# A change to a kernel

A Trainium2 kernel in raw Bass. Each change is traced through the code before it is run; then its result is given, and at the end why.

## The inputs

From the reference program:

~~~python
kernel_name = 'mk_flamingo_gated_d2_seqx_r8_c0b0f7'
~~~

The reference program's inputs, by name, type and shape:

~~~text
x: float32 [64, 64, 256]
ctx_512: float32 [64, 64, 64]
g_xattn: float32 [2]
g_ffn: float32 [2]
L0_ffn_gate_w: float32 [64, 256]
L0_ffn_gu_w: float32 [64, 128, 256]
L0_ffn_dp_w: float32 [64, 256, 64]
L0_ffn_sh_gate_w: float32 [64, 256]
L0_ffn_sh_up_w: float32 [64, 256]
L0_ffn_sh_down_w: float32 [256, 64]
L0_ffn_sh_gate1_w: float32 [1, 256]
L1_xattn_Wc: float32 [256, 256]
L1_xattn_bc: float32 [256]
L1_ffn_w_fc: float32 [1024, 256]
L1_ffn_w_proj: float32 [256, 1024]
~~~

## The kernel

This version passes the check below. Parts that the changes do not touch are left out, as marked.

~~~python
import numpy as np
import concourse.bass as bass
from concourse import mybir
ALU = mybir.AluOpType
ACT = mybir.ActivationFunctionType
AX = mybir.AxisListType
F32 = mybir.dt.float32
F16 = mybir.dt.float16
BF16 = mybir.dt.bfloat16
I32 = mybir.dt.int32
RMAX = bass.bass_isa.ReduceOp.max
P = 128
B, S, H = 64, 64, 256
# ... lines 14 to 16 left out
E, I = 64, 64
NPAIR = E // 2
CH = 512
NCH = B * S // CH
# ... lines 21 to 50 left out
FLOOR = 1.5 * 2.0 ** 14
# ... lines 52 to 57 left out
NX = 4
# ... lines 59 to 145 left out
def chunks(eng, body):
    body(0, False, True)
    with eng.Fori(1, NCH - 1) as c:
        body(c, True, True)
    body(NCH - 1, True, False)
# ... lines 151 to 158 left out
def flamingo_block(nc, x_in, ctx, ctxT, gates, consts, wpairs, wsmall, wshdown, wc_in, bc_in, wfc_in, wproj_in, out):
# ... lines 160 to 174 left out
    AM, HM, FS = sb("AM", [P, NT]), sb("HM", [P, NCH * NF // FGRP]), sb("FS", [P, 24])
# ... lines 176 to 293 left out
    CX = [arena[:, n * 2 * CH:(n + 1) * 2 * CH] for n in range(NX)]
    UX = [arena[:, n * 2 * CH:(n + 1) * 2 * CH] for n in range(NX, 2 * NX)]
# ... lines 296 to 383 left out
    fnames = ("one", "tp_ready", "xf_ready", "am_done", "amx", "ams", "abs_ready", "c_done", "sx_ready", "u_done", "x8_ready",
              "wam", "was", "wabs", "wc_done", "wu_done", "w8_ready", "hm_done",
              "hr", "fs", "h_ready", "r_ready", "hs_ready", "hc_done", "hu_done", "y_ready", "y_done")
    F = {n: sem("f_" + n) for n in fnames}
    with nc.Block() as block:
# ... lines 389 to 396 left out
        def _(sp):
# ... lines 398 to 496 left out
            with sp.Fori(0, NCH) as c:
# ... lines 498 to 501 left out
            for i in range(2):
                sp.wait_ge(stored[i], 16 * NCH)
        @block.gpsimd
        def _(pool):
# ... lines 506 to 519 left out
            def attention(layer, a):
                nk, d, npair, w, _, _ = attention_shape(layer)
                ones = cv(f"ones{layer}")
                if layer == 0:
                    pool.wait_ge(d_small, 16 * 4)
                else:
                    pool.wait_ge(M["ye"], NGG)
                    pool.wait_ge(M["ya"], NGG)
                    pool.memset(one_row, 1.0).then_inc(F["one"], 1)
                for j in range(2):
                    pool.memset(VD[j].rearrange("p b w -> p (b w)"), 0.0).then_inc(a["vd_set"], 1)
                pool.wait_ge(a["vd_set"], 2)
                for j in range(2):
                    for b in range(2):
                        pool.tensor_copy(VD[j][:, b, 0:npair * w].rearrange("p (n w) -> p n w", w=w)[:, :, C:w],
                                         ones.rearrange("p (n k) -> p n k", k=nk)).then_inc(a["vd_set"], 1)
                def step(t, j):
                    if layer == 1:
                        post, pre = inside(t - 2), inside(t + 4)
                        if post:
                            pool.wait_ge(LND["mv"], STAT_BASE[3] + t - 1)
                        if pre:
                            pool.wait_ge(LNA["mv"], STAT_BASE[2] + t + 5)
                        slots = slice(j, 3 + j, 2) if post and pre else slice(2 + j, 3 + j) if post else slice(j, j + 1)
                        if post or pre:
                            rstd(slots, mv, ve, rs, LND, t + 5, post + pre)
                    if layer == 0 and inside(t, 0, HT):
                        for n in (2 * t, 2 * t + 1):
                            pool.wait_ge(whi_done, 2 * n + 2)
                            pool.tensor_tensor(gu_view(n, SW), stage[n % 2][0].rearrange("p m e i -> p e m i"), gu_view(n, 0), ALU.subtract).then_inc(wlo_done, 1)
                            pool.wait_ge(wlo_done, 2 * n + 1)
                            stand_alone(pool, side_v)
                            pool.tensor_tensor(RW[I:P, 2 * n:2 * n + 2, KT * P:SW], stage[n % 2][1][I:P],
                                               RW[I:P, 2 * n:2 * n + 2, KT * P:SW], ALU.subtract).then_inc(wlo_done, 1)
                            pool.wait_ge(wlo_done, 2 * n + 2)
                            stand_alone(pool, side_v)
                    if layer == 0 and inside(t + 4, 0, HT):
                        pool.wait_ge(LNA["mv"], t + 5)
                        slot = (t + 4) % 4
                        deviations(*(v[:, slot:slot + 1, :] for v in (mv, ve, rs)), 1)
                if layer == 0:
                    for t in range(-4, HT + 1):
                        step(t, t % 2)
                else:
                    pool.wait_ge(LNA["mv"], STAT_BASE[2] + 1)
                    rstd(slice(0, 1), mv, ve, rs, LND, 1, 1)
                    for t in range(-3, LAST + 1):
                        for n in range(5 * (t + 3), min(5 * (t + 4), 8 * HT)):
                            gather(8 * HT + n)
                        step(t, t % 2)
            def gather(n):
                t, k = n // 8, n % 8
                if n >= NYA:
                    pool.wait_ge(d_ya[n % NYA], 16 * (n // NYA))
                if n >= 16:
                    pool.wait_ge(M["cb"], n - 15)
                pool.indirect_dma_start(MINE[t // HT][t % 2][:, k, :], None, ys[t // HT],
                                        bass.IndirectOffsetOnAxis(ap=idx[:, t, k:k + 1], axis=0)).then_inc(d_ya[n % NYA], 16)
            attention(0, A[0])
            for part in range(NHALF):
                for q in range(NB):
                    pool.wait_ge(LND["mv"], HT * part + QT * (q + 1))
                    pool.wait_ge(LNA["rs"], HT * (2 * part + 1) + QT * q)
                    deviations(row_mr[q], ve, row_mr[q][:, :, 1:2], QT)
                for t in range(HT * part, HT * (part + 1)):
                    b, i = t // QT, t % QT
                    if t == QT:
                        pool.wait_ge(LNA["mv"], NT)
                        deviations(own_mr, ver_own, own_mr[:, :, 1:2], HT)
                    pool.wait_ge(R_["place"], place_at("index", b))
                    for n in range(t * 8, t * 8 + 8):
                        if n >= NSENT:
                            pool.wait_ge(sent[n % NSENT], 16 * (n // NSENT))
                        pool.indirect_dma_start(xs[part], bass.IndirectOffsetOnAxis(ap=at_row[part][:, t % HT, n % 8:n % 8 + 1], axis=0), ROW[b][:, i, :].bitcast(F32), None).then_inc(sent[n % NSENT], 16)
            for i in range(2):
                pool.wait_ge(d_ys[i], 16 * NG // 2)
            for n in range(8 * HT):
                gather(n)
            for i in range(2):
                pool.wait_ge(d_ys[i], 16 * NGG // 2)
# ... lines 600 to 605 stand in the diff
                pool.wait_ge(F["u_done"], c + 1)
                pool.tensor_tensor(X8[:, :, c * CH:(c + 1) * CH], ux.rearrange("p (k t) -> p k t", k=KT),
                                   cx.rearrange("p (k t) -> p k t", k=KT), ALU.subtract).then_inc(F["x8_ready"], 1)
        @block.scalar
        def _(act):
            def weight_magnitudes(n):
                act.wait_ge(F["was"], 4)
                if n >= 2:
                    act.wait_ge(F["w8_ready"], n - 1)
                src = (WF, WP)[n // 2][:, (n % 2) * 2 * CH:(n % 2 + 1) * 2 * CH]
                act.activation(CW8[n % 2], src, ACT.Abs, scale=FS[:, 18 + n // 2:19 + n // 2]).then_inc(F["wabs"], 1)
            act.wait_ge(d_small, 16 * 4)
            act.activation(tg[:, :], gate[:, :], ACT.Tanh).then_inc(tanh_done, 1)
            def high_keys(n):
                b0, b1 = PIECES[n]
                act.wait_ge(d_kt[min(n, 1)], 32)
                act.copy(KH[:, b0:b1, :].rearrange("p b t -> p (b t)"), KF[:, b0 * S:b1 * S]).then_inc(kt_hi, 1)
            high_keys(0)
            def attention(layer, a, part=0):
                nk, d, npair, w, nmx, nsc = attention_shape(layer)
                lo, hi = span(layer, part)
                within = lambda t: inside(t, lo, hi)
                def blocks(v, half):
                    at = v[half * S:(half + 1) * S, 0, half * d:(half + 1) * d]
                    return bass.AP(at.tensor, at.offset, [list(at.ap[0]), [4 * W0, 2], [w + 2 * d, npair], [1, d]])
                act.wait_ge(a["vd_set"], 6)
                if layer == 1:
                    act.wait_ge(d_ctx[0], 32 + 32)
                def exps(t, j, u):
                    n = t * 2 * nsc + u
                    back = 4 // (2 * nsc)
                    if past(t, back):
                        act.wait_ge(a["pv_ready"], t - back + 1)
                    act.wait_ge(a["sc_ready"], n + 1)
                    act.activation(EX[(u + (0 if nsc == 2 else 2 * j)) % 4], bank[4 + u % 2][:, :], ACT.Exp,
                                   scale=d ** -0.5).then_inc(a["ex_ready"], 1)
                def high_weights(n):
                    act.wait_ge(d_stage[n % 2], 48 * (n // 2 + 1))
                    act.copy(gu_view(n, 0), stage[n % 2][0].rearrange("p m e i -> p e m i")).then_inc(whi_done, 1)
                    act.copy(RW[:, 2 * n:2 * n + 2, KT * P:SW], stage[n % 2][1]).then_inc(whi_done, 1)
                def step(t, j):
                    if within(t):
                        for u in range(nsc):
                            exps(t, j, u)
                    if layer == 0 and part == 0 and within(t):
                        high_weights(2 * t)
                    if within(t):
                        for u in range(nsc, 2 * nsc):
                            exps(t, j, u)
                    if layer == 0 and part == 0 and within(t):
                        high_weights(2 * t + 1)
                    if within(t + 2):
                        if past(t, 0):
                            act.wait_ge(a["sc_ready"], (t + 1) * 2 * nsc)
                        act.wait_ge(a["t1_ready"], t + 3)
                        act.copy(Q1[j], bank[0][:, :].rearrange("p (g s) -> p g s", g=G)).then_inc(a["q_hi"], 1)
                    if within(t + 1):
                        act.wait_ge(a["t2_ready"], t + 2)
                        act.copy(Q2[1 - j][0:w], bank[1][0:w, :].rearrange("p (g s) -> p g s", g=G)).then_inc(a["q2_ready"], 1)
                    if layer == 1 and within(t - 1):
                        act.wait_ge(a["ont_ready"], t)
                        act.copy(ONT[1 - j], bank[7][:, 0:H].rearrange("p (k t) -> p k t", k=KT)).then_inc(a["onts_ready"], 1)
                    if within(t):
                        act.wait_ge(a["pv_ready"], t + 1)
                        if past(t, 1):
                            act.wait_ge(a["ot_ready"], t)
                        act.copy(PVS[0:w].rearrange("p g (b s) -> p g b s", b=2),
                                 bank[6][0:w, :].rearrange("p (b g s) -> p g b s", b=2, g=G)).then_inc(a["pvs_ready"], 1)
                    if within(t + 2):
                        if layer == 0 and t in (-2, 2, HT - 2):
                            act.wait_ge(d_ctx[t > 0], 64 if t > 2 else 32)
                        if layer == 1 and known(t) and t == 2:
                            act.wait_ge(d_ctx[1], 64 + 7 * 32)
                        if past(t, 0):
                            act.wait_ge(a["pv_ready"], t + 1)
                        for half in range(2):
                            act.copy(blocks(VD[j], half), V[half * S:(half + 1) * S, bass.ds((t + 2) * 2, 2), :]
                                     .rearrange("p b (n r) -> p b n r", r=2 * d)[:, :, :, half * d:(half + 1) * d]).then_inc(a["vd_ready"], 1)
                    if layer == 0 and known(t) and -1 <= t < 3:
                        high_keys(t + 2)
# ... lines 686 to 776 left out
            for c in range(NCH):
                if c >= NX:
                    act.wait_ge(F["x8_ready"], c - NX + 1)
                part = XF[:, :, c * CH:(c + 1) * CH]
                act.activation(CX[c % NX].rearrange("p (k t) -> p k t", k=KT), part, ACT.Abs, scale=FS[:, 17:18]).then_inc(F["abs_ready"], 1)
                if c >= 1:
                    act.activation(UX[c % NX].rearrange("p (k t) -> p k t", k=KT), part, ACT.Copy, scale=FS[:, 11:12]).then_inc(F["sx_ready"], 1)
            act.wait_ge(F["fs"], 1)
            def squares(c, j):
# ... lines 786 to 791 left out
                for f in range(NF):
                    if past(c, 1) or f >= 4:
                        act.wait_ge(F["hs_ready"], c * NF + f - 3)
                    act.wait_ge(F["h_ready"], NCH * NF // FGRP + c * NF + f + 1)
# ... lines 796 to 799 left out
            tiles(act, NCH, squares)
        @block.vector
        def _(dve):
# ... lines 803 to 839 left out
            def quantise(src, inv, cc, uu, n, kind):
                dve.wait_ge(F[{"w": "wabs", "": "abs_ready"}[kind]], n + 1)
                dve.tensor_scalar(cc, cc, FLOOR, None, ALU.max).then_inc(F[kind + "c_done"], 1)
                dve.wait_ge(F[kind + "c_done"], n + 1)
                dve.scalar_tensor_tensor(uu, src, inv, cc, ALU.mult, ALU.add).then_inc(F[kind + "u_done"], 1)
# ... lines 845 to 1164 left out
            for h in range(NHALF):
                dve.tensor_scalar(AB[0:E, h, :], tcv("tix")[0:E], offc[0:E, h:h + 1], None, ALU.is_ge).then_inc(R_["table"], 1)
            dve.wait_ge(R_["table"], 3 * NHALF + 7)
            dve.tensor_tensor(OH[0:E], AB[0:E], AT[0:E], ALU.subtract).then_inc(R_["table"], 1)
            dve.wait_ge(R_["est"], 3)
            for h in range(NHALF):
                dve.scalar_tensor_tensor(RO[0:1, h, :], bank[7][0:1, h * TILES:(h + 1) * TILES], -1.0, tcv("t128")[0:1], ALU.mult, ALU.add).then_inc(R_["table"], 1)
            est = bank[6][0:1, 0:NHALF * TILES].rearrange("p (h n) -> p h n", h=NHALF)
            dve.tensor_scalar(TAB[0:1, :, 0, :], est, float(E - 1), None, ALU.min).then_inc(R_["table"], 1)
            dve.wait_ge(R_["table"], 4 * NHALF + 9)
            dve.scalar_tensor_tensor(RO[0:1], est, float(RS), RO[0:1], ALU.mult, ALU.add).then_inc(R_["table"], 1)
            dve.wait_ge(R_["table"], 4 * NHALF + 10)
            dve.tensor_scalar(TAB[0:1, :, 1, :], RO[0:1], float(E * RS), None, ALU.min).then_inc(R_["table"], 1)
            for h in range(NHALF):
                own = P1[h]
                dve.scalar_tensor_tensor(own, OFF[:, h:h + 1, :].to_broadcast([P, HT, E]), float(P), own, ALU.mult, ALU.add).then_inc(R_["table"], 1)
            dve.wait_ge(R_["table"], 5 * NHALF + 11)
            for t in range(NT):
                dve.max(P8[:, t, :], P1[t // HT][:, t % HT, :]).then_inc(R_["table"], 1)
            dve.wait_ge(R_["table"], MAXED)
            dve.tensor_scalar(TILE_OF, P8, 1.0 / P, -0.5 - 0.5 / P, ALU.mult, ALU.add).then_inc(R_["table"], 1)
            dve.tensor_scalar(GROUP_OF, P8, 0.25 / P, -0.5 - 0.125 / P, ALU.mult, ALU.add).then_inc(R_["table"], 1)
            dve.wait_ge(R_["table"], MAXED + 1)
            dve.tensor_scalar(TILE_OF, TILE_OF, WHOLE, None, ALU.add).then_inc(R_["table"], 1)
            dve.wait_ge(R_["table"], MAXED + 2)
            dve.tensor_scalar(GROUP_OF, GROUP_OF, WHOLE, None, ALU.add).then_inc(R_["table"], 1)
            dve.wait_ge(R_["table"], MAXED + 3)
            dve.tensor_scalar(TILE_OF, TILE_OF, WHOLE, None, ALU.subtract).then_inc(R_["table"], 1)
            dve.wait_ge(R_["table"], MAXED + 4)
            dve.tensor_scalar(GROUP_OF, GROUP_OF, WHOLE, None, ALU.subtract).then_inc(R_["table"], 1)
            dve.wait_ge(R_["table"], MAXED + 5)
            dve.scalar_tensor_tensor(TILE_OF, TILE_OF, (1.0 - P * GT) / GT, P8, ALU.mult, ALU.add).then_inc(R_["table"], 1)
            dve.wait_ge(R_["table"], MAXED + 7)
            dve.scalar_tensor_tensor(GROUP_OF, GROUP_OF, P - 1.0, TILE_OF, ALU.mult, ALU.add).then_inc(R_["table"], 1)
            dve.wait_ge(R_["table"], MAXED + 8)
            dve.wait_ge(d_fill, FILLS)
            dve.tensor_scalar(idx[:, :, :], GROUP_OF, float(GT), -float(GT), ALU.mult, ALU.add).then_inc(R_["table"], 1)
            dve.wait_ge(R_["table"], TABLE_DONE)
            for j in range(2):
                dve.memset(IL[j][I:P], 0.0)
            def turned_rows(g):
                dve.wait_ge(R_["tp"], TURNS + 2 * g + 2)
                if g >= 2:
                    dve.wait_ge(M["gu"], (g - 1) * GT)
                dve.tensor_copy(XTP[g % 2][:, :, 2 * P:4 * P].rearrange("p n (i t) -> p n i t", i=2), tpb[1].rearrange("p i n t -> p n i t")).then_inc(M["xd"], 1)
            turned_rows(0)
            for g in range(NGG + 1):
                j = g % 2
                if g + 1 < NGG:
                    turned_rows(g + 1)
                add(3 * (g - FIRST_ADD), 8 * HT)
                if g < NGG:
                    dve.wait_ge(M["sl"], g + 1)
                    if g >= 2:
                        dve.wait_ge(M["ih"], g - 1)
                        dve.wait_ge(M["il"], g - 1)
                    dve.tensor_tensor(IN[j], gub[j][I:P, :], SL[j], ALU.mult).then_inc(M["in"], 1)
                add(3 * (g - FIRST_ADD) + 1, 8 * HT)
                if g >= 1:
                    i = g - 1
                    dve.wait_ge(M["dn"], i + 1)
                    if i >= 2:
                        dve.wait_ge(d_ys[i % 2], 16 * (i // 2))
                    dve.tensor_copy(YS[i % 2][:, 0:2, :], yb[i % 2][0]).then_inc(M["ye"], 1)
                add(3 * (g - FIRST_ADD) + 2, 8 * HT)
                if g < NGG:
                    dve.wait_ge(M["ih"], g + 1)
                    if g >= 2:
                        dve.wait_ge(M["dn"], g - 1)
                    dve.tensor_copy(IH[j][I:P], IH[j][0:I]).then_inc(M["ih2"], 1)
                    dve.tensor_tensor(IL[j][0:I], IN[j].rearrange("p (q t) -> p q t", q=GT), IH[j][0:I], ALU.subtract).then_inc(M["il"], 1)
            attention(1, A[1])
            dve.wait_ge(F["am_done"], NT)
            biggest(FS[:, 0:1], AM[:, :], F["am_done"])
            everywhere(FS[:, 3:4], 1, 2, F["ams"])
            dve.wait_ge(F["ams"], 1)
            dve.tensor_scalar(FS[:, 8:9], FS[:, 3:4], 1.0 / FP8_MAX, 1e-6, ALU.mult, ALU.max).then_inc(F["ams"], 1)
            dve.wait_ge(F["ams"], 2)
            dve.reciprocal(FS[:, 11:12], FS[:, 8:9]).then_inc(F["ams"], 1)
            dve.wait_ge(F["ams"], 3)
# ... lines 1245 to 1261 stand in the diff
                    dve.tensor_reduce(HM[:, n:n + 1], bank8[:, half * FGRP * CH:(half + 1) * FGRP * CH], AX.X, ALU.max).then_inc(F["hm_done"], 1)
            dve.wait_ge(F["hm_done"], 2 * NCH)
            dve.tensor_reduce(FS[:, 6:7], HM[:, :], AX.X, ALU.max).then_inc(F["hr"], 1)
            everywhere(FS[:, 7:8], 1, 3, F["ams"])
            dve.wait_ge(F["ams"], 6)
            dve.tensor_scalar(FS[:, 20:21], FS[:, 7:8], 0.0, FS[:, 16:17], ALU.max, ALU.mult).then_inc(F["ams"], 1)
            dve.wait_ge(F["ams"], 7)
            dve.tensor_scalar(FS[:, 21:22], FS[:, 20:21], 1.0 / ROOT_MAX, 1e-3, ALU.mult, ALU.max).then_inc(F["ams"], 1)
            dve.wait_ge(F["ams"], 8)
            dve.reciprocal(FS[:, 20:21], FS[:, 21:22]).then_inc(F["ams"], 1)
            dve.wait_ge(F["ams"], 9)
            dve.tensor_tensor(FS[:, 22:23], FS[:, 20:21], FS[:, 16:17], ALU.mult).then_inc(F["fs"], 1)
            dve.tensor_scalar(FS[:, 15:16], FS[:, 21:22], FS[:, 21:22], FS[:, 10:11], ALU.mult, ALU.mult).then_inc(F["ams"], 1)
            dve.wait_ge(F["ams"], 10)
            dve.tensor_scalar(FS[:, 23:24], FS[:, 15:16], tg[:, 3:4], None, ALU.mult).then_inc(F["ams"], 1)
            dve.wait_ge(F["ams"], 11)
            def rounding(c, j):
                for f in range(NF):
                    n = c * NF + f
                    dve.wait_ge(F["hs_ready"], n + 1)
                    cc = H8[j][:, f, :]
                    if f == 0 and past(c, 2):
                        dve.wait_ge(F["y_ready"], (c - 1) * 2)
                    dve.tensor_scalar(cc, HS[f % 4], SHORT_GRID, SHORT_FLOOR, ALU.mult, ALU.max).then_inc(F["hc_done"], 1)
                    dve.wait_ge(F["hc_done"], n + 1)
                    dve.tensor_tensor(U8[j][:, f, :], HS[f % 4], cc, ALU.subtract).then_inc(F["hu_done"], 1)
                if past(c, 1):
                    finish(c - 1, 1 - j)
            def finish(c, j):
                for i in range(2):
                    dve.wait_ge(F["y_ready"], 2 * c + i + 1)
                    if past(c, 1):
                        dve.wait_ge(stored[i], 16 * c)
                    dve.scalar_tensor_tensor(YO[i], bank[4 + 2 * j + i][:, :], FS[:, 23:24],
                                             x[:, bass.ds(c * TPC + 2 * i, 2), :].rearrange("p a h -> p (a h)"),
                                             ALU.mult, ALU.add).then_inc(F["y_done"], 1)
            tiles(dve, NCH, rounding)
            finish(NCH - 1, (NCH - 1) % 2)
        @block.tensor
        def _(pe):
            def attention(layer, a, part=0):
                nk, d, npair, w, nmx, nsc = attention_shape(layer)
                lo, hi = span(layer, part)
                within = lambda t: inside(t, lo, hi)
                gpu = G // nmx
                if layer == 0:
                    pe.wait_ge(d_small, 16 * 4)
                ln = HT * part if layer == 0 else OUT_BASE
                def maxima(t, j, u):
                    n = t * nmx + u
                    if past(t, 1) or u >= 2:
                        pe.wait_ge(a["mx_done"], n - 1)
                    for g in range(gpu):
                        for b in range(2):
                            mm = pe.matmul(bank[2 + u % 2][b * S:(b + 1) * S, g * nk * S:(g + 1) * nk * S],
                                           Q1[j][:, u * gpu + g, b * S:(b + 1) * S], KD1[j][:, b, 0:nk * S],
                                           start=True, stop=True)
                    mm.then_inc(a["mx_ready"], 1)
                def scores(t, j, u):
                    n = t * 2 * nsc + u
                    if past(t, 1) or u >= 2:
                        pe.wait_ge(a["ex_ready"], n - 1)
                    b, first = u // nsc, 2 * (u % nsc)
                    for p in range(2):
                        o = bank[4 + u % 2][:, p * 256:(p + 1) * 256]
                        kc = slice((first + p) * P, (first + p + 1) * P)
                        pe.matmul(o, KD1[j][:, b, kc], Q1[j][:, :, b * S:(b + 1) * S], start=True, stop=False)
                        mm = pe.matmul(o, KD2[j][0:w, b, kc], Q2[j][0:w, :, b * S:(b + 1) * S], start=False, stop=True)
                    mm.then_inc(a["sc_ready"], 1)
                def values(t, j, b):
                    if b == 0:
                        pe.wait_ge(a["vd_ready"], 2 * t + 2)
                        if past(t, 1):
                            pe.wait_ge(a["pvs_ready"], t)
                    pe.wait_ge(a["ex_ready"], t * 2 * nsc + (b + 1) * nsc)
                    for p in range(npair):
                        e = EX[(b * nsc + p // 2 + (0 if nsc == 2 else 2 * j)) % 4]
                        mm = pe.matmul(bank[6][0:w, b * 256:(b + 1) * 256], VD[j][:, b, p * w:(p + 1) * w],
                                       e[:, (p % 2) * 256:(p % 2 + 1) * 256], start=(p == 0), stop=(p == npair - 1))
                    if b == 1:
# ... lines 1342 to 1583 left out
            def first_pass(c, j):
                pe.wait_ge(F["x8_ready"], c + 1)
# ... lines 1586 to 1611 left out
            tiles(pe, NCH, first_pass)
            pe.wait_ge(F["hr"], 1)
            spread(FS[:, 6:7])
            tiles(pe, NCH, second_pass)
            c, j = NCH - 1, (NCH - 1) % 2
# ... lines 1617 to 1662 left out
~~~

## The check

Each version is built for the chip and then run in the instruction-level simulator with its race detector on. The run must end, and the outputs must be finite and agree with the reference within bounds. A version can fail by a data race, a semaphore race, a deadlock, NaN or inf, wrong values, a read of memory that it has not written, or a refusal by the build. The simulator fills memory that was never written with NaN and refuses most reads of bytes that still belong to an earlier tile. The race detector takes semaphore waits and drains, with what follows from them, as order. Queue order serves between TensorE's matmuls and transposes, except in the row-tile case below; on another engine it does not order a compute instruction's write after an earlier compute instruction's read, whatever the distance. It also counts as data races, when nothing orders them, two engines on one PSUM bank and 32-partition quadrant, reads included; two matmuls from different row tiles of one tiling mode into one bank and quadrant; and two Pool instructions in which different Q7 cores both read or both write the same 16 partitions, the cores being counted from each operand's start partition. A wait on an engine's compute instruction covers its earlier compute instructions. Most reads of SBUF or PSUM bytes last written under another tensor's name are refused, padding included.

## Change 1, to the kernel above

~~~diff
--- before.py
+++ after.py
@@ -600,6 +600,9 @@
             attention(1, A[1])
             for c in range(1, NCH):
                 cx, ux = CX[c % NX], UX[c % NX]
+                pool.wait_ge(F["u_done"], c)
+                pool.wait_ge(F["abs_ready"], c + 1)
+                pool.tensor_scalar(cx, cx, FLOOR, None, ALU.max).then_inc(F["c_done"], 1)
                 pool.wait_ge(F["sx_ready"], c)
                 pool.wait_ge(F["c_done"], c + 1)
                 pool.tensor_tensor(ux, ux, cx, ALU.add).then_inc(F["u_done"], 1)
@@ -1245,17 +1248,11 @@
             dve.tensor_scalar(FS[:, 17:18], FS[:, 11:12], GRID, None, ALU.mult).then_inc(F["ams"], 1)
             dve.tensor_tensor(FS[:, 16:17], FS[:, 8:9], FS[:, 9:10], ALU.mult).then_inc(F["ams"], 1)
             dve.wait_ge(F["ams"], 5)
-            def grid_x(c):
-                dve.wait_ge(F["abs_ready"], c + 1)
-                dve.tensor_scalar(CX[c % NX], CX[c % NX], FLOOR, None, ALU.max).then_inc(F["c_done"], 1)
             both = lambda ap: ap.rearrange("p (k t) -> p k t", k=KT)
             quantise(XF[:, :, 0:CH], FS[:, 11:12], both(CX[0]), both(UX[0]), 0, "")
             dve.wait_ge(F["u_done"], 1)
             dve.tensor_tensor(X8[:, :, 0:CH], both(UX[0]), both(CX[0]), ALU.subtract).then_inc(F["x8_ready"], 1)
-            grid_x(1)
             for c in range(NCH):
-                if c + 2 < NCH:
-                    grid_x(c + 2)
                 for half in range(2):
                     n = 2 * c + half
                     dve.wait_ge(F["h_ready"], n + 1)
~~~

### Trace

1. Hunk by hunk.
   - Pool loop, `c` = 1..NCH-1: adds `wait_ge(F["u_done"], c)`, `wait_ge(F["abs_ready"], c + 1)` and an in-place `tensor_scalar` max on `CX[c % NX]`, incrementing `c_done`.
   - DVE prologue: removes the definition of `grid_x` (its `abs_ready` wait, the max on `CX`, the `c_done` increment).
   - DVE: removes `grid_x(1)` after the chunk 0 subtract.
   - DVE loop: removes `grid_x(c + 2)` for c = 0..5.
   NCH = 64*64/512 = 8 and NX = 4.

2. Counts of `c_done`. `quantise(..., 0, "")` on DVE gives 1. Pool adds one for each c in 1..7, reaching 8. Before, `grid_x(1)` and `grid_x(2..7)` gave the same 7. Pool's `wait_ge(F["c_done"], c + 1)` needs 2 at c=1, 5 at c=4 and 8 at c=7, each given by its own preceding max. Counts match.

3. Can DVE's `wait_ge(F["c_done"], 1)` inside `quantise` be met by Pool's increment? Pool's first max waits for `u_done` >= 1. The only increment able to raise `u_done` from 0 is DVE's `scalar_tensor_tensor`, issued after that `c_done` wait. Pool's own `u_done` increment comes later still. The new wait closes this for `c_done`.

4. `u_done`: DVE makes 1, Pool makes 2..8. Pool's add at c=1 follows Pool's wait for 1, so the order of the increments is fixed. DVE's `wait_ge(F["u_done"], 1)` can only be met by DVE's increment. Pool's waits for c at c=2, 4, 7 are met by its own previous add. No cycle arises.

5. Data in CX and UX at c=1: ACT writes `CX[1]` with `abs_ready` = 2 and `UX[1]` with `sx_ready` = 1. Pool waits for 2 before the max, for 1 and `c_done` 2 before the add, and for `u_done` 2 before the subtract. At c=4, ACT rewrites `CX[0]` after `x8_ready` >= 1, and Pool waits for `abs_ready` 5. At c=7 it waits for `abs_ready` 8 and `sx_ready` 7. Pool's read-after-write has semaphore waits throughout. The operands are SBUF with an immediate, so Pool's lack of PSUM access is not touched.

6. `x8_ready` also has two producers. For chunk 0, DVE issues
   `dve.wait_ge(F["u_done"], 1)` and `dve.tensor_tensor(X8[:, :, 0:CH], ...).then_inc(F["x8_ready"], 1)`.
   For chunks 1..7, Pool's subtract increments it. What puts DVE's increment before Pool's first one?
   Before the change, Pool's c=1 add waited for `c_done` >= 2, made by `grid_x(1)`, which DVE issued after the chunk 0 subtract. A wait on that max covers DVE's earlier instructions, so the chunk 0 subtract was included.
   Now `c_done` = 2 is Pool's own. The only DVE instruction Pool waits on is the `u_done` = 1 one, which precedes the chunk 0 subtract.

7. Could ACT carry the missing order? Pool at c=1 needs `abs_ready` 2 and `sx_ready` 1. ACT waits on `x8_ready` only under `if c >= NX`, so chunks 0..3 have no such wait. Neither semaphore implies DVE's subtract has finished. DVE's subtract and Pool's max/add/subtract chain both start from `u_done` = 1 and nothing joins them before they increment `x8_ready`. The suspicion stands.

8. Consumers. PE's `first_pass` opens with `pe.wait_ge(F["x8_ready"], c + 1)`: at c=0 it wants 1, meaning chunk 0. Pool's chunk 1 increment can supply that 1 while DVE's write of `X8[:, :, 0:CH]` is unordered. ACT's c=4 wait, `x8_ready` >= 1, has the same defect: it then overwrites `CX[0]`, which DVE's subtract reads. Pool's chain is three operations long, and the Trainium skill's GPSIMD reference puts two-input elementwise work near twice the Vector engine's time, so DVE would usually win. That is timing, not order, and the race detector accepts only waits and drains.

9. Remaining removals: DVE's loop keeps `h_ready` waits for its `HM` reductions, and no printed DVE read there needs `c_done` or CX. Later Pool chunks increment `x8_ready` in Pool's own waited sequence, so only the first two increments are unordered. No deadlock appears: Pool's c=1 depends only on DVE chunk 0 and ACT.

10. Forecast: values would probably come out right by timing, and no count is short. The fault, present on every schedule, is that `x8_ready` is incremented by DVE and by Pool without order, so PE's wait for 1 can be met by either. The unordered X8 and CX accesses follow from that same fault, so a semaphore race ranks ahead of a data race.

Verdict before the run: it fails with a semaphore race (chance of passing: 6 in 100).

### Result

The version failed with a semaphore race.

~~~text
SemaphoreRace: Pool (I-6393) increments semaphore 228:f_x8_ready from 1 to 2 and is not ordered after Activation (I-8904)'s wait for it >= 1, which can be met by DVE (I-14272) (incremented it to 1) and also by this update: on hardware the wait may pass after either.
~~~

## Trying a fix

Step 6 found it: I-6393 is Pool's chunk 1 subtract, I-14272 DVE's chunk 0 subtract, and I-8904 ACT's wait at c = 4 (step 8). Pool must increment `x8_ready` only after DVE's increment; a wait before its subtract serves ACT and PE together.

~~~diff
--- before.py
+++ after.py
@@ -608,4 +608,5 @@
                 pool.tensor_tensor(ux, ux, cx, ALU.add).then_inc(F["u_done"], 1)
                 pool.wait_ge(F["u_done"], c + 1)
+                pool.wait_ge(F["x8_ready"], c)
                 pool.tensor_tensor(X8[:, :, c * CH:(c + 1) * CH], ux.rearrange("p (k t) -> p k t", k=KT),
                                    cx.rearrange("p (k t) -> p k t", k=KT), ALU.subtract).then_inc(F["x8_ready"], 1)
~~~

At c = 1 only DVE can supply the 1, so Pool's increment to 2 follows it. At c = 2 to 7 Pool's previous subtract supplies c, so no count falls short and no cycle arises. ACT's rewrite of `CX[0]` and PE's first read of `X8` then follow DVE's subtract. The remaining risk is a left-out part that relied on DVE's removed `abs_ready` waits. Chance of passing: 90 in 100.

The patched version passed the check.

The pass confirms that the added wait closes the reported fault and brings no other that the check finds; the patched version was not run on a chip. The patch cures the fault and keeps the whole change. It gives up only the overlap of Pool's chunk 1 subtract with DVE's chunk 0 subtract. For c = 2 to 7 Pool's own increment already meets the wait, so one wait for 1 ahead of the loop would also serve.

## Why change 1 failed

By the check's rule that a wait on an engine's compute instruction covers its earlier compute instructions, `grid_x(1)`, issued after DVE's chunk 0 subtract, had ordered that subtract before Pool's add. Without it, Pool's increment broke the deciding rule: an increment that a wait did not count, but that can also meet it, is safe only when ordered after the wait or after the increments it counted.

On a chip, a Pool increment arriving first would let Activation overwrite `CX[0]` while DVE reads it, or PE read chunk 0 of `X8` too early. Timing makes this unlikely, since Pool needs three operations, but the Trainium skill's SBUF page says Pool can lock DVE's second input out for a whole instruction. Not run.

The trace in hindsight. Step 6 decided it, step 7 excluded Activation as a substitute, and step 8 named its c=4 wait, the one in the message; step 10 put PE's wait first, and the message names neither PE nor a fault there. Step 9 is false where it says that only the first two increments are unordered: Pool's later chunks wait for its own `u_done` and for Activation, whose `x8_ready` waits Pool's own increments can meet, so nothing printed orders DVE's increment before any of Pool's seven. The verdict does not rest on that sentence. The result bears out step 8's point about timing: DVE did increment first in the run, and the checker still objected. The data races on `X8` and `CX[0]` were not reported; the patched version orders both, because DVE's increment now precedes Pool's. No deciding line was left out.

To carry over. When work moves from one engine to another, list what the removed increment also proved about that engine's earlier instructions. If a semaphore has two producers, check for each wait that the increments it does not count are still ordered after the wait or after the increments it counts. A wait only on an instruction that the first producer issued before its increment does not give that order.
